# A change to a kernel

A Trainium2 kernel in raw Bass. Each change is traced through the code before it is run; then its result is given, and at the end why.

## The inputs

From the reference program:

~~~python
kernel_name = 'mk_conv_seq_d4_conv_nchw256_r4_002b4e'
~~~

The reference program's inputs, by name, type and shape:

~~~text
x: float32 [8, 64, 24, 24]
L0_conv_w_off: float32 [27, 64, 3, 3]
L0_conv_b_off: float32 [27]
L0_conv_w_dcn: float32 [64, 64, 3, 3]
L0_conv_b_dcn: float32 [64]
L0_conv_gamma: float32 [64]
L0_conv_beta: float32 [64]
L0_conv_running_mean: float32 [64]
L0_conv_running_var: float32 [64]
L1_conv_w_off: float32 [27, 64, 3, 3]
L1_conv_b_off: float32 [27]
L1_conv_w_conv: float32 [64, 64, 3, 3]
L1_conv_b_conv: float32 [64]
L1_conv_gamma: float32 [64]
L1_conv_beta: float32 [64]
L1_conv_run_mean: float32 [64]
L1_conv_run_var: float32 [64]
L2_conv_w1: float32 [64, 64, 3, 3]
L2_conv_w2: float32 [64, 64, 3, 3]
L2_conv_w_mask: float32 [1, 64, 1, 1]
L2_conv_b_mask: float32 [1]
L3_conv_w_q_right: float32 [1, 64]
L3_conv_w_v_right: float32 [32, 64]
L3_conv_w_up: float32 [64, 32]
L3_conv_b_up: float32 [64]
L3_conv_w_q_left: float32 [32, 64]
L3_conv_w_v_left: float32 [32, 64]
L3_conv_cr_wq: float32 [8, 64]
L3_conv_cr_bq: float32 [8]
L3_conv_cr_wk: float32 [8, 64]
L3_conv_cr_bk: float32 [8]
L3_conv_cr_wv: float32 [64, 64]
L3_conv_cr_bv: float32 [64]
L3_conv_gamma: float32 [1]
~~~

## The kernel

This version passes the check below. Parts that the changes do not touch are left out, as marked.

~~~python
import itertools
from contextlib import ExitStack
import numpy as np
from concourse import bass, mybir
ALU = mybir.AluOpType
ACT = mybir.ActivationFunctionType
AX = mybir.AxisListType.X
F32 = mybir.dt.float32
F16 = mybir.dt.float16
B, C, H, W = 8, 64, 24, 24
HW = H * W
PAIRS = B // 2
HP, WP = H + 2, W + 2
HALF = HW // 2
HR = H // 2
TAPS = 9
EPS = 1e-5
SIDE = 8
NT = H // SIDE
TILES = NT * NT
SCALE16 = 1024.0
REACH = (2, 1)
REACH_MARGIN = 0.01
GUARD = 8
G = 4
NG = H // G
GP = G * W
CQ = 8
# ... lines 29 to 38 left out
    first = max(0, cy * SIDE - REACH[l] - shift)
    last = min(H, cy * SIDE + SIDE + REACH[l] - shift)
# ... lines 41 to 52 left out
        self.sem = ctx.enter_context(nc.semaphore(name))
# ... lines 54 to 58 left out
class Ring:
# ... lines 60 to 65 left out
        for u, (item, _, _) in enumerate(items):
            total[u % n] += fills(item)
            self.place[item] = (u % n, total[u % n])
        self.before = {item: items[u - n][0] if u >= n else None for u, (item, _, _) in enumerate(items)}
        self.last = {u % n: item for u, (item, _, _) in enumerate(items)}
        assert len(self.place) == len(items)
        self.full = [Signal(nc, ctx, f"{name}{t}_full", total[t]) for t in range(n)]
    def tile(self, item):
        return self.tiles[self.place[item][0]]
# ... lines 75 to 80 left out
    def may_fill(self, i, item):
        if self.before[item] is None:
            return self.read[self.last[self.place[item][0]]][0](i, 0)
        return self.emptied(i, self.before[item])
# ... lines 85 to 97 left out
    for item in PREPARE:
# ... lines 99 to 101 left out
        elif item in kinds:
# ... lines 103 to 109 left out
def build(nc, a, out):
    ctx = ExitStack()
    with ctx:
        def sb(name, shape, dt=F32):
            return ctx.enter_context(nc.sbuf_tensor(name, shape, dt))
# ... lines 115 to 120 left out
        work_t = [ctx.enter_context(nc.psum_tensor(f"work{s}_ps", [128, 2, 512], F32)) for s in range(2)]
        att_t = [ctx.enter_context(nc.psum_tensor(f"att{s}_ps", [128, 512], F32)) for s in range(2)]
        ysum = ctx.enter_context(nc.psum_tensor("ysum", [128, 2, 512], F32))
        const = {n: sb(f"{n}_sb", list(v.shape), v.dtype) for n, v in a.items() if n != "x"}
        woff, boff, wdcn, bn = const["woff"], const["boff"], const["wdcn"], const["bn"]
        grid, unit, selp, sely, selx, part = (const[n] for n in ("grid", "unit", "selp", "sely", "selx", "part"))
        bnw = sb("bnw", [128, 2, 4])
        zero16 = sb("zero16", [128, 512], F16)
        xd = [sb(f"xd{n}", [128, 2, HW]) for n in range(2)]
        xpad = [sb(f"xpad{n}", [128, HP, WP]) for n in range(3)]
        hpad = sb("hpad", [128, HP, WP])
        mpad = sb("mpad", [128, HP, WP])
        coords = sb("coords", [96, HW])
        msk = sb("msk", [96, HW])
        off16 = sb("off16", [128, GUARD + HW + GUARD], F16)
        mask16 = sb("mask16", [128, GUARD + HW + GUARD], F16)
# ... lines 137 to 144 stand in the diff
        shared = sb("shared", [128, HP * W + 3 * HW])
        hmax = shared[:, 0:HP * W].rearrange("p (h w) -> p h w", w=W)
        dil, lgt, lgd = (shared[:, HP * W + n * HW:HP * W + (n + 1) * HW] for n in range(3))
        relu1 = dil
        c2 = lgd
        x3 = sb("x3", [128, HW])
        pl = [sb(f"pl{n}", [128, HW]) for n in range(2)]
        small = sb("small", [128, 24])
        reach = sb("reach", [64, 2, 32])
        wide = sb("wide", [1, 2], mybir.dt.int32)
        ublk = sb("ublk", [128, 128])
        xt = [sb(f"xt{n}", [128, HW]) for n in range(2)]
        xt.append(xt[0])
        xcol = x3[:]
        qs = sb("qs", [128, NG, GP])
        kraw = sb("kraw", [128, NG * W])
        ks = sb("ks", [128, NG, 4, W])
        vs = sb("vs", [GP, 2, NG, 128])
# ... lines 163 to 169 stand in the diff
        ow = pl
        mix = ow[0]
        ares = [xt[0], xt[1], sb("ares", [128, HW])]
        share = ares[2]
# ... lines 174 to 176 left out
        other_borders = ctx.enter_context(nc.semaphore("borders_set"))
# ... lines 178 to 180 left out
        x1_padded = sig("x1_padded", 4)
# ... lines 182 to 192 left out
        hatx_hi = sig("hatx_hi", 6)
# ... lines 194 to 198 left out
        wide_read = ctx.enter_context(nc.semaphore("wide_read"))
# ... lines 200 to 288 left out
        work = Ring(nc, ctx, "work", work_t, items, fills=lambda item: 4 if item[0] == "z" else 1)
# ... lines 290 to 301 left out
        att = Ring(nc, ctx, "att", att_t, items)
        n_first, n_const = len(FIRST), len(const) - len(FIRST)
        block = ctx.enter_context(nc.Block())
        NMX, SUM, RCP, XS, XR, CTX, SE, SA, SR, XM, XA, AVG, U, BUPN = 0, 2, 4, 6, 7, 8, 9, 10, 11, 12, 13, 14, 15, 16
# ... lines 306 to 317 left out
        def at(view, start, dims):
            return bass.AP(view.tensor, view.offset + start, [view.ap[0]] + [list(d) for d in dims])
        def y_summed(i, l):
            return prod_used(i, l * TAPS * 8)
        def half_rows(cy, l, ky):
            first, last = row_window(l, ky, cy)
# ... lines 324 to 337 left out
        def _(sp):
# ... lines 339 to 363 left out
        def z_copy(i, eng, copy, signal, l, t):
            item = ("z", l, t)
            eng.wait_ge(*work.filled(i, item))
            copy(zt[:, t, :].rearrange("p (j n) -> p j n", j=2),
                 work.tile(item)[:, :, 0:HALF]).then_inc(signal.sem, 1)
# ... lines 369 to 372 left out
        def n_x(l):
            return NT * H * width(l)
# ... lines 375 to 377 left out
        def _(pool):
            nc.gpsimd.memset(xpad[0][:], 0.0).then_inc(s_border, 1)
# ... lines 380 to 383 left out
            def convolve(i, between):
# ... lines 385 to 391 left out
                for l in range(2):
                    if l == 1:
                        pool.wait_ge(*x1_padded(i, 4))
                        for s in range(2):
                            copy(in_tiles(xd[1][s * C:(s + 1) * C, s, :]),
                                 by_tile(xpad[1][s * C:(s + 1) * C])).then_inc(xd1_ready.sem, 1)
                        pool.wait_ge(*xd1_ready(i, 2))
                    between(l * STEPS_PER_LAYER)
                    for kind, t in preparation(between, l, "ym"):
                        k = l * 3 + t
                        if kind == "y":
                            n, hat, hat16 = n_y(l, t), hatf_y[k % 2], haty[t]
                            pool.wait_ge(*haty_f(i, k + 1))
# ... lines 405 to 411 stand in the diff
            def attend(i, part, x=0):
                if part == "qkv":
                    pool.wait_ge(*xt_ready(i, max(2, x + 1)))
# ... lines 415 to 417 left out
                if part == "log":
# ... lines 419 to 423 left out
                    p_b = by_image(pr, 1).unsqueeze(2).broadcast_to([GP, 2 * NG, G, W])
                    k_b = const["blk"][:].unsqueeze(1).broadcast_to([GP, 2 * NG, G, W])
                    nc.gpsimd.tensor_tensor(pb[:, 1], p_b, k_b, ALU.mult).then_inc(pb_ready[1].sem, 1)
            run(pool, convolve, attend)
        @block.scalar
        def _(act):
# ... lines 430 to 436 stand in the diff
                for l in range(2):
                    act.wait_ge(*y_summed(i, l))
                    between(l * STEPS_PER_LAYER)
                    for kind, t in preparation(between, l, ("z", "y", "x", "exp", "mask")):
# ... lines 441 to 444 left out
                        if kind == "exp":
# ... lines 446 to 450 left out
                            nc.scalar.activation(msk[64:96, :], msk[64:96, :], ACT.Ln, bias=1.0).then_inc(mask_step.sem, 1)
# ... lines 452 to 454 left out
                        if kind == "y":
                            hat = hatf_y[k % 2]
                            n = n_y(l, t)
                            act.wait_ge(*work.filled(i, ("y", l, t)))
# ... lines 459 to 465 stand in the diff
                                                 scale=-SCALE16).then_inc(haty_f.sem, 1)
                        if kind == "x":
                            hat = hatf_x[k % 2]
                            n = n_x(l)
                            act.wait_ge(*work.filled(i, ("x", l, t)))
                            act.wait_ge(*hatx_done(i, max(0, k - 1)))
                            nc.scalar.activation(two(hat, n), work.tile(("x", l, t))[0:96, :, 0:n // 2],
# ... lines 473 to 476 left out
                    for k in range(TAPS):
                        item = ("hx", l, k)
                        n = n_x(l)
                        act.wait_ge(*work.filled(i, item))
                        act.wait_ge(*prod_ready(i, (l * TAPS + max(0, k - 2)) * NT))
                        nc.scalar.copy(hx[k % 3][:, 0:n].rearrange("p (x h n) -> p h x n", x=NT, h=2),
                                       work.tile(item)[:, :, 0:n // 2].rearrange("p h (x n) -> p h x n", x=NT)).then_inc(hx_ready.sem, 1)
                        between(step_tap(l, k))
                    act.wait_ge(*y_summed(i, l + 1))
                    for j in range(2):
                        for s in range(2):
# ... lines 488 to 490 left out
                            nc.scalar.activation(dst, grid3(ysum[j * C:(j + 1) * C, s, 0:HALF]), ACT.Relu,
                                                 bias=bnw[own, l, 3:4], scale=bnw[own, l, 2:3]).then_inc((x1_padded, y_read)[l].sem, 1)
            def softmax_exp(i, n, name):
                for h in range(2):
                    item = (name, h)
                    act.wait_ge(*att.filled(i, item))
                    nc.scalar.copy(pl[n][:, h * HALF:(h + 1) * HALF], att.tile(item)[:, 0:HALF]).then_inc(pl_ready[n].sem, 1)
# ... lines 498 to 500 left out
            def attend(i, part, x=0):
# ... lines 502 to 505 left out
                if part == "scale":
                    act.wait_ge(*att.filled(i, ("scale",)))
                    nc.scalar.activation(small[:, SE:SE + 1], att.tile(("scale",))[:, 0:1], ACT.Exp,
                                         bias=small[:, BUPN:BUPN + 1], scale=-1.0).then_inc(sc_exp.sem, 1)
# ... lines 510 to 512 left out
                    nc.scalar.activation(pl[1][:], pl[1][:], ACT.Ln, bias=1.0).then_inc(pp_step.sem, 1)
                    act.wait_ge(*pp_step(i, 2))
                    nc.scalar.activation(pl[1][:], pl[1][:], ACT.Exp, scale=-1.0).then_inc(pp_gate.sem, 1)
                if part == "qkv":
                    act.wait_ge(*att.filled(i, ("k", x)))
                    nc.scalar.activation(kraw[:], att.tile(("k", x))[:, 0:NG * W],
                                         ACT.Identity, bias=const["bk"][:, 0:1]).then_inc(k_raw.sem, 1)
                    for d in range(2):
                        for h in range(2):
                            item = ("v", x, d, h)
                            act.wait_ge(*att.filled(i, item))
                            nc.scalar.copy(vs[:, d, 3 * h:3 * h + 3, :],
                                           att.tile(item)[0:GP, 0:384].rearrange("p (g c) -> p g c", g=3)).then_inc(v_ready.sem, 1)
# ... lines 526 to 531 left out
                if part == "gap":
# ... lines 533 to 539 left out
                    nc.scalar.activation(share[:], share[:], ACT.Ln, bias=1.0).then_inc(g_step.sem, 1)
                if part == "turn":
                    for j in range(3):
                        item = ("p", x, 1, j)
                        act.wait_ge(*att.filled(i, item))
                        nc.scalar.copy(pt[:, 1, 4 * j:4 * j + 4, :],
                                       att.tile(item)[0:GP, 0:384].rearrange("p (g c) -> p g c", g=4)).then_inc(pt_ready[1].sem, 1)
                if part == "out":
                    act.wait_ge(*g_log(i, x + 1))
                    nc.scalar.activation(share[:], share[:], ACT.Exp).then_inc(g_ready.sem, 1)
                    for d in range(2):
                        for h in range(2):
# ... lines 552 to 558 left out
                            nc.scalar.activation(dst, src, ACT.Identity, bias=const["bv"][:, 0:1]).then_inc(o_ready.sem, 1)
            run(act, convolve, attend)
        @block.vector
        def _(dve):
# ... lines 563 to 569 stand in the diff
            v.tensor_scalar(bnw[:, :, 0], bn[:, :, 4], EPS, None, ALU.add).then_inc(s_bn, 1)
            dve.wait_ge(s_bn, 2)
            v.reciprocal(bnw[:, :, 0], bnw[:, :, 1]).then_inc(s_bn, 1)
            dve.wait_ge(s_bn, 3)
            v.tensor_tensor(bnw[:, :, 2], bnw[:, :, 0], bn[:, :, 1], ALU.mult).then_inc(s_bn, 1)
            dve.wait_ge(s_bn, 4)
            v.tensor_tensor(bnw[:, :, 1], bn[:, :, 0], bn[:, :, 3], ALU.subtract).then_inc(s_bn, 1)
            dve.wait_ge(s_bn, 5)
            v.tensor_tensor(bnw[:, :, 1], bnw[:, :, 1], bnw[:, :, 2], ALU.mult).then_inc(s_bn, 1)
            dve.wait_ge(s_bn, 6)
            v.tensor_tensor(bnw[:, :, 3], bnw[:, :, 1], bn[:, :, 2], ALU.add).then_inc(s_bn, 1)
# ... lines 581 to 587 stand in the diff
                ky, kx = divmod(k, 3)
                r0, r1 = row_window(l, ky, cy)
                n = width(l)
                bank, first = spread_at(l, ky, cy)
                out_view = prod[k % 2][cy][:, 0:NT * (r1 - r0) * n].rearrange("p (x r n) -> p x r n", x=NT, n=n)
                return v.tensor_tensor(out_view,
                                       at(work.tile(("hy", l, k))[:, bank, :], first + column(l, kx, 0)[0],
                                          [(SIDE, NT), (W, r1 - r0), (1, n)]),
# ... lines 596 to 611 left out
            def convolve_wide(i, l):
# ... lines 613 to 615 left out
                runs = dve.snap(wide_runs)
                batch = 0
                for h in range(2):
                    for k, c in itertools.product(range(3), range(NT)):
# ... lines 620 to 631 stand in the diff
                        if cy == 0:
                            for cx in range(NT):
                                v.tensor_copy(hx[0][:, cx * HALF:(cx + 1) * HALF], work_t[cx // 2][:, cx % 2, 0:HALF])
                            v.drain()
                        for cx in range(NT):
                            last = v.tensor_tensor(prod[0][cx][:, 0:HALF], work_t[1][:, 1, 0:HALF],
                                                   hx[0][:, cx * HALF:(cx + 1) * HALF], ALU.mult)
                        last.then_inc(wide_read, 1)
            def convolve(i, between):
                for l in range(2):
                    if l == 1:
                        w(x1_padded(i, 4))
                        for s in range(2):
                            v.tensor_copy(in_tiles(xd[1][(1 - s) * C:(2 - s) * C, s, :]),
                                          by_tile(xpad[1][s * C:(s + 1) * C])).then_inc(xd1_moved.sem, 1)
# ... lines 647 to 656 left out
                    v.tensor_copy(off16[0:64, GUARD:GUARD + HW], coords[0:64, :]).then_inc(offs_hi.sem, 1)
# ... lines 658 to 663 left out
                    for kind, t in preparation(between, l, ("z", "m", "log", "mask", "reach")):
# ... lines 665 to 682 left out
                        if kind == "mask":
                            w(mask_ready(i, l + 1))
                            v.tensor_scalar(mask16[64:96, GUARD:GUARD + HW], coords[64:96, :], MASK_SCALE, None,
                                            ALU.mult).then_inc(mask_hi.sem, 1)
                            w(mask_hi(i, l + 1))
                            v.scalar_tensor_tensor(out=mask16[96:128, GUARD:GUARD + HW], in0=coords[64:96, :], scalar=MASK_SCALE,
                                                   in1=mask16[64:96, GUARD:GUARD + HW],
                                                   op0=ALU.mult, op1=ALU.subtract).then_inc(mask_lo.sem, 1)
                        if kind == "m":
                            n = n_x(l)
                            k = l * 3 + t
                            item = ("m", l, t)
                            hat = hatf_x[k % 2]
                            w(work.filled(i, item))
                            w(hatx_f(i, k + 1))
# ... lines 698 to 704 stand in the diff
                    names = [f"dve_{name}_{nc.next_id()}" for name in ("wide", "narrow", "joined")]
                    is_wide = dve.value_load(wide[0:1, l:l + 1], min_val=0, max_val=1)
                    dve.br_cond(is_wide == 0, names[1], names[0]).branch_hint(hint)
# ... lines 708 to 727 left out
                v.tensor_tensor(rows(xpad[2], 0, H), rows(xpad[1], 0, H), grid3(relu1), ALU.add).then_inc(x2_ready.sem, 1)
                w(work.filled(i, ("gate",)))
                v.tensor_scalar(halves(lgt), work.tile(("gate",))[:, :, 0:HALF], const["bm"][:, 0:1], None,
                                ALU.add).then_inc(lgt_ready.sem, 1)
# ... lines 732 to 745 left out
                for h in range(2):
                    w(work.filled(i, ("conv1",)) if h else first_half(i, 3))
                    v.scalar_tensor_tensor(out=rows(hpad, h * HR, (h + 1) * HR),
                                           in0=grid3(work.tile(("conv1",))[:, h, 0:HALF]), scalar=0.0,
                                           in1=grid3(dil[:, h * HALF:(h + 1) * HALF]),
                                           op0=ALU.max, op1=ALU.mult).then_inc(h_ready.sem, 1)
                w(gate_ready(i, 1))
                for h in range(2):
                    w(work.filled(i, ("conv2",)) if h else first_half(i, 4))
                    v.scalar_tensor_tensor(out=grid3(c2[:, h * HALF:(h + 1) * HALF]),
                                           in0=grid3(work.tile(("conv2",))[:, h, 0:HALF]), scalar=0.0,
                                           in1=rows(mpad, h * HR, (h + 1) * HR),
                                           op0=ALU.max, op1=ALU.mult).then_inc(c2_relu.sem, 1)
                w(c2_relu(i, 2))
                v.tensor_tensor(grid3(c2), grid3(c2), rows(mpad, 0, H), ALU.mult).then_inc(c2_gated.sem, 1)
# ... lines 761 to 770 left out
            def attend(i, part, x=0):
# ... lines 772 to 779 left out
                    v.tensor_scalar(ublk[:], const["oneb"][:], small[:, U:U + 1], None, ALU.mult).then_inc(ublk_ready.sem, 1)
                if part == "pixel":
# ... lines 782 to 787 left out
                    v.tensor_tensor(small[:, XR:XR + 1], small[:, XS:XS + 1], small[:, RCP:RCP + 1],
                                    ALU.mult).then_inc(xs_ready.sem, 1)
                    softmax_max(i, 1)
                if part == "ctx":
# ... lines 792 to 796 left out
                    v.tensor_scalar(pl[1][:], pl[1][:], small[:, RCP + 1:RCP + 2], None, ALU.mult).then_inc(pp_ready.sem, 1)
                if part == "scale":
# ... lines 799 to 803 left out
                    v.tensor_scalar(xt[0][:], x3[:], small[:, SR:SR + 1], None, ALU.mult).then_inc(xt_ready.sem, 1)
                    w(pp_gate(i, 1))
                    v.tensor_tensor(xt[1][:], x3[:], pl[1][:], ALU.mult).then_inc(xt_ready.sem, 1)
                if part == "qkv":
# ... lines 808 to 815 left out
                    v.tensor_tensor(ks[:], kraw[:].rearrange("p (g v) -> p g v", g=NG).unsqueeze(2).broadcast_to([128, NG, 4, W]),
                                    const["kblk"][:].unsqueeze(1).broadcast_to([128, NG, 4, W]),
                                    ALU.mult).then_inc(k_ready.sem, 1)
                flat = es[:].rearrange("p g b v -> p (g b) v")
                probs = pr[:].rearrange("p g b v -> p (g b) v")
                if part == "energy":
                    for h in range(2):
                        item = ("e", x, h)
                        w(att.filled(i, item))
                        v.tensor_tensor(es[:, 3 * h:3 * h + 3].rearrange("p g b v -> p g (b v)"),
                                        att.tile(item)[0:GP, 0:HALF].rearrange("p (g n) -> p g n", g=3),
                                        const["emask"][:].unsqueeze(1).broadcast_to([GP, 3, 4 * W]), ALU.add).then_inc(e_ready.sem, 1)
# ... lines 828 to 837 left out
                if part == "log":
# ... lines 839 to 841 left out
                    v.tensor_tensor(probs, probs, st[:, 4, :].unsqueeze(2).broadcast_to([GP, 4 * NG, W]),
                                    ALU.mult).then_inc(p_norm.sem, 1)
                    w(p_norm(i, x + 1))
                    v.tensor_tensor(pb[:, 0], by_image(pr, 0).unsqueeze(2).broadcast_to([GP, 2 * NG, G, W]),
                                    const["blk"][:].unsqueeze(1).broadcast_to([GP, 2 * NG, G, W]),
# ... lines 847 to 853 stand in the diff
                        item = ("d", x, h)
                        w(att.filled(i, item))
                        v.tensor_copy(gap[:, h * HALF:(h + 1) * HALF], att.tile(item)[:, 0:HALF]).then_inc(d_ready.sem, 1)
                if part == "turn":
                    for j in range(3):
                        item = ("p", x, 0, j)
                        w(att.filled(i, item))
                        v.tensor_copy(pt[:, 0, 4 * j:4 * j + 4, :],
                                      att.tile(item)[0:GP, 0:384].rearrange("p (g c) -> p g c", g=4)).then_inc(pt_ready[0].sem, 1)
# ... lines 863 to 865 left out
                if part == "mix":
# ... lines 867 to 870 left out
                    v.tensor_tensor(mix[:], mix[:], share[:], ALU.mult).then_inc(m_mul.sem, 1)
# ... lines 872 to 874 left out
                    v.scalar_tensor_tensor(out=ares[x][:], in0=mix[:], scalar=const["gamma"][:, 0:1], in1=xt[x][:],
                                           op0=ALU.mult, op1=ALU.add).then_inc(a_ready.sem, 1)
# ... lines 877 to 879 left out
            run(dve, convolve, attend)
        @block.tensor
        def _(pe):
# ... lines 883 to 889 stand in the diff
                    mm(tile[:, b, :], zero16[:, 0:128], zero16[:], start=True, stop=True)
            wide_runs = pe.alloc_register("wide_runs_pe")
            pe.reg_mov(wide_runs, 0)
            def conv(i, item, weights, src, m, inputs):
                w(work.may_fill(i, item))
                for h in range(2):
                    w(inputs[h])
                    for k in range(TAPS):
                        r = k // 3 + h * HR
                        last = mm(work.tile(item)[0:m, h, 0:HALF], weights[:, k, :],
                                  src[:, r:r + HR, k % 3:k % 3 + W], start=(k == 0), stop=(k == TAPS - 1))
                    if h == 0:
                        last.then_inc(first_half.sem, 1)
                last.then_inc(work.full_sem(item), 1)
            def spread_x(i, l, k):
# ... lines 905 to 909 left out
                for h in range(2):
                    last = mm(work.tile(item)[:, h, 0:n], selx[:, ky, :], hatx[kx][:, h * n:(h + 1) * n], start=True, stop=True)
                last.then_inc(work.full_sem(item), 1)
            def spread_y(i, l, k, cys):
# ... lines 914 to 919 left out
                for cy in cys:
                    r0, r1 = row_window(l, ky, cy)
                    n = (r1 - r0) * W
                    first = sum(e - f for f, e in row_windows(l, ky)[:cy]) * W
                    bank, c0 = spread_at(l, ky, cy)
                    last = mm(work.tile(item)[:, bank, c0:c0 + n], sely[:, kx, :], haty[ky][:, first:first + n],
                              start=True, stop=True, skip_group_check=True)
                last.then_inc(work.full_sem(item) if 1 in cys else hy_first.sem, 1)
            def add_up(l, k, cys):
# ... lines 929 to 933 left out
                for cx in range(NT):
                    c0, ca, cb = column(l, kx, cx)
                    for cy, j, a0, a1 in jobs:
                        r0, r1 = row_window(l, ky, cy)
                        for s in range(2):
                            own = slice(s * C, (s + 1) * C)
                            last = mm(at(ysum[j * C:(j + 1) * C, s, :], (a0 - j * HR) * W + ca, [(W, a1 - a0), (1, cb - ca)]),
                                      zt[own, NT * cy + cx, k * C:(k + 1) * C],
                                      at(prod[k % 2][cy][own, :], (cx * (r1 - r0) + a0 - r0) * n + ca - c0,
                                         [(n, a1 - a0), (1, cb - ca)]),
# ... lines 944 to 949 stand in the diff
                w(hx_ready(i, (l + 1) * TAPS))
                def coordinates(tile, select, src, first, h):
                    return mm(tile, select, src[first:128, GUARD + h * HALF:GUARD + (h + 1) * HALF], start=True, stop=True)
                for h in range(2):
                    for k, c in itertools.product(range(3), range(NT)):
                        if batch:
                            w((wide_read, runs * WIDE_BATCHES + batch))
                        coordinates(work_t[0][0:96, 0, 0:HALF], selp[:, 3 * k + c, :], off16, 0, h).then_inc(wide_full, 1)
                        batch += 1
                    for k, c in itertools.product(range(3), range(NT)):
                        w((wide_read, runs * WIDE_BATCHES + batch))
                        coordinates(work_t[0][0:96, 0, 0:HALF], selp[:, 9 + 3 * k + c, :], off16, 0, h)
                        coordinates(work_t[0][0:96, 1, 0:HALF], selp[64:128, 18 + k, :], mask16, 64, h).then_inc(wide_full, 1)
                        batch += 1
                    for k, cy in itertools.product(range(TAPS), range(NT)):
# ... lines 965 to 974 left out
                        pe.nop(nofuse=True)
                        for cx in range(NT):
                            for s in range(2):
                                own = slice(s * C, (s + 1) * C)
                                last = mm(ysum[h * C:(h + 1) * C, s, 0:HALF], zt[own, NT * cy + cx, k * C:(k + 1) * C],
                                          prod[0][cx][own, 0:HALF], start=False, stop=True, skip_group_check=True)
                                if h == 1 and k == TAPS - 1 and cy == NT - 1 and cx == NT - 1:
                                    last.then_inc(prod_used.sem, TAPS * 4)
# ... lines 983 to 988 stand in the diff
                        w((loaded, 16 * n_const))
                    between(l * STEPS_PER_LAYER)
                    hint = pe.mark_branch_hint_location()
                    for kind, t in preparation(between, l, "zyxm"):
                        item = (kind, l, t)
                        tile = work.tile(item)
                        if kind == "z":
                            if t == 0:
                                if l == 0:
                                    w(x_loaded(i, 64))
# ... lines 999 to 1006 stand in the diff
                                    pixels = xd[l][own, s, t * SIDE * SIDE:(t + 1) * SIDE * SIDE]
# ... lines 1008 to 1014 stand in the diff
                            for cy, (r0, r1) in enumerate(row_windows(l, t)):
                                end = first + (r1 - r0) * W
                                for b in range(2):
# ... lines 1018 to 1024 stand in the diff
                            w(coords_ready(i, l + 1))
# ... lines 1026 to 1038 stand in the diff
                    if l == 0:
                        w(y_read(i, 0))
                    else:
                        w(x1_padded(i, 4))
# ... lines 1043 to 1048 stand in the diff
                    w(reach_flag(i, l + 1))
                    pe.nop(nofuse=True)
                    names = [f"pe_{name}_{nc.next_id()}" for name in ("wide", "narrow", "joined")]
                    is_wide = pe.value_load(wide[0:1, l:l + 1], min_val=0, max_val=1)
                    pe.br_cond(is_wide == 0, names[1], names[0]).branch_hint(hint)
                    with nc.body(names[0], valid_engines=[pe.engine]):
                        for k in range(TAPS):
                            pe.sem_inc(hy_first.sem, 1)
                            pe.sem_inc(work.full_sem(("hy", l, k)), 1)
# ... lines 1058 to 1063 left out
                    with nc.body(names[1], valid_engines=[pe.engine]):
                        spread_y(i, l, 0, (0, 2))
                        spread_y(i, l, 0, (1,))
                        for k in range(TAPS):
# ... lines 1068 to 1072 left out
                            if k + 1 < TAPS:
                                spread_y(i, l, k + 1, (1,))
                            w(prod_ready(i, (l * TAPS + k) * NT + 3))
                            add_up(l, k, (1,))
# ... lines 1077 to 1082 stand in the diff
                    last = mm(work.tile(("gate",))[:, h, 0:HALF], const["wm"][:],
                              xpad[2][:, 1 + h * HR:1 + (h + 1) * HR, 1:W + 1], start=True, stop=True)
                last.then_inc(work.full_sem(("gate",)), 1)
                conv(i, ("conv1",), const["w1"], xpad[2], 128, [x2_ready(i, 1)] * 2)
                conv(i, ("conv2",), const["w2"], hpad, 128, [h_ready(i, 2)] * 2)
            def one(i, item, lhsT, rhs, m):
                w(att.may_fill(i, item))
                mm(att.tile(item)[0:m, 0:rhs.shape[-1]], lhsT, rhs, start=True, stop=True).then_inc(att.full_sem(item), 1)
            def attend(i, part, x=0):
# ... lines 1092 to 1110 left out
                if part == "qkv":
# ... lines 1112 to 1115 left out
                    for h in range(2):
                        item = ("q", x, h)
                        w(att.may_fill(i, item))
                        for r in range(G):
                            for d in range(2):
                                dst = att.tile(item)[64 * d:64 * d + 64, 0:HALF].rearrange("p (g r n) -> p g r n", g=3, r=G)
                                last = mm(dst[:, :, r, :], const["wq"][:, r, :], views[d][:, 3 * h:3 * h + 3, r, :],
                                          start=True, stop=True, skip_group_check=True)
                        last.then_inc(att.full_sem(item), 1)
                    item = ("k", x)
                    w(att.may_fill(i, item))
                    for r in range(G):
                        for d in range(2):
                            last = mm(att.tile(item)[64 * d:64 * d + 64, 0:NG * W].rearrange("p (g n) -> p g n", g=NG),
                                      const["wk"][:, r, :], views[d][:, :, r, :], start=(r == 0), stop=(r == G - 1),
                                      skip_group_check=True)
                    last.then_inc(att.full_sem(item), 1)
                    w(xcol_ready(i, x + 1))
                    for d, h in dh:
                        item = ("v", x, d, h)
                        w(att.may_fill(i, item))
                        for g in range(3):
                            last = mm(att.tile(item)[0:GP, g * 128:(g + 1) * 128], (src, xcol)[d][:, (3 * h + g) * GP:(3 * h + g + 1) * GP], const["wv"][:],
                                      start=True, stop=True, skip_group_check=True)
                        last.then_inc(att.full_sem(item), 1)
                if part == "energy":
                    w(q_ready(i, 2 * x + 2))
                    w(k_ready(i, x + 1))
                    for h in range(2):
                        item = ("e", x, h)
                        w(att.may_fill(i, item))
                        for g in range(3):
                            last = mm(att.tile(item)[0:GP, g * 4 * W:(g + 1) * 4 * W], qs[:, 3 * h + g, :],
# ... lines 1149 to 1155 left out
                if part == "gap":
                    w(lset_ready(i, x + 1))
                    for h in range(2):
# ... lines 1159 to 1163 left out
                        last = mm(sums, const["pick"][:, 1, :],
                                  lset[:].rearrange("p g (r n) -> p n g r", r=G)[:, h * HR:(h + 1) * HR],
                                  start=False, stop=True)
                        last.then_inc(att.full_sem(item), 1)
                if part == "turn":
                    for s in range(2):
                        w(pb_ready[s](i, x + 1))
                        for j in range(3):
                            item = ("p", x, s, j)
                            w(att.may_fill(i, item))
                            for q in range(4):
                                last = nc.tensor.transpose(att.tile(item)[0:GP, q * GP:(q + 1) * GP],
                                                           pb[:, s, 4 * j + q].rearrange("p r v -> p (r v)"), const["ident"][:])
                            last.then_inc(att.full_sem(item), 1)
                if part == "out":
# ... lines 1179 to 1181 left out
                    for d, h in dh:
                        item = ("o", x, d, h)
                        w(att.may_fill(i, item))
                        for g in range(3):
                            for s in range(2):
                                j = 3 * h + g
                                last = mm(att.tile(item)[s * C:(s + 1) * C, g * GP:(g + 1) * GP],
                                          vs[:, d, j, s * C:(s + 1) * C], pt[:, s, 2 * j + d, :],
                                          start=True, stop=True, skip_group_check=True)
                        last.then_inc(att.full_sem(item), 1)
# ... lines 1192 to 1203 left out
        for block, part in enumerate((t[..., 0:18:2], t[..., 1:18:2], t[..., 18:27])):
            out[s, :, :, 32 * block + 9 * s:32 * block + 9 * s + 9] = part
    return out.reshape(2 * C, TAPS, 96)
def offset_bias(b):
    out = np.zeros(96, np.float32)
    for s in range(2):
        for block, part in enumerate((b[0:18:2], b[1:18:2], b[18:27])):
            out[32 * block + 9 * s:32 * block + 9 * s + 9] = part
    return out
def group_weights(w):
    out = np.zeros((2, C, G, 2, G, CQ), np.float32)
    for s in range(2):
# ... lines 1216 to 1228 stand in the diff
            for c in range(NT):
                for kind, shift, index, u in ((0, ky, 3 * ky + c, kx), (1, kx, 9 + 3 * kx + c, ky)):
                    own = selp[:, index, u, :, s]
# ... lines 1232 to 1234 left out
                    own[one] = 2.0 * (shift - 1 - SIDE * c - np.arange(SIDE))
            selp[64 + 9 * s + k, 18 + kx, ky, :, s] = 1.0 / MASK_SCALE
            selp[96 + 9 * s + k, 18 + kx, ky, :, s] = 1.0 / MASK_SCALE
    sely = np.zeros((3, 2, 2, SIDE, 3, 2, SIDE, SIDE), np.float16)
    selx = np.zeros((3, 2, 2, SIDE, 3, 2, SIDE, SIDE), np.float16)
# ... lines 1240 to 1242 left out
    part = np.zeros((3, 2, 2 * SIDE, 3), np.float32)
# ... lines 1244 to 1253 left out
    pick = np.zeros((NG, 2, 2, 2, 2, C), np.float32)
    kblk = np.zeros((2, 2, G * CQ, 2, 2, W), np.float32)
    for s in range(2):
        for d in range(2):
            pick[:, d, s, d, s, :] = 1 - 2 * d
            kblk[d, s, :, d, s, :] = 1.0
    gblk = np.repeat(np.eye(NG, dtype=np.float32), 4, axis=0)
    oneb = np.zeros((2, C, 2, C), np.float32)
    for s in range(2):
# ... lines 1263 to 1272 stand in the diff
    from concourse.bass_utils import run_bass_kernel_spmd
    p = {n: np.asarray(v) for n, v in inputs.items()}
    def norm(l, names):
        return np.stack([np.concatenate([p[f"L{l}_conv_{n}"]] * 2) for n in names], axis=1)
    def spread(v):
        return diagonal(np.broadcast_to(v.reshape(C, 1), (C, C)), C, C)
    bq = np.zeros((2, G, CQ, G, W), np.float32)
# ... lines 1280 to 1283 left out
    arrays = {
# ... lines 1285 to 1297 left out
        "bq": np.tile(bq.reshape(2 * G * CQ, GP), (2, 1)), "bk": np.tile(p["L3_conv_cr_bk"], 4 * G)[:, None],
# ... lines 1299 to 1309 left out
~~~

## The check

Each version is built for the chip and then run in the instruction-level simulator with its race detector on. The run must end, and the outputs must be finite and agree with the reference within bounds. A version can fail by a data race, a semaphore race, a deadlock, NaN or inf, wrong values, a read of memory that it has not written, or a refusal by the build. The simulator fills memory that was never written with NaN and refuses most reads of bytes that still belong to an earlier tile.

## Change 1, to the kernel above

~~~diff
--- before.py
+++ after.py
@@ -137,8 +137,8 @@
         y_most = x_most = NT * H * width(0)
         hatf_y = [sb(f"hatf_y{n}", [96, y_most]) for n in range(2)]
         hatf_x = [sb(f"hatf_x{n}", [96, x_most]) for n in range(2)]
-        haty = [sb(f"haty{n}", [96, y_most], F16) for n in range(3)]
-        hatx = [sb(f"hatx{n}", [96, x_most], F16) for n in range(3)]
+        haty = [sb(f"haty{n}", [128, y_most], F16) for n in range(3)]
+        hatx = [sb(f"hatx{n}", [128, x_most], F16) for n in range(3)]
         hx = [sb(f"hx{n}", [128, x_most]) for n in range(3)]
         zt = sb("zt", [128, TILES, TAPS * C])
         prod = [[sb(f"prod{n}{cy}", [128, NT * width(0) * width(0)]) for cy in range(NT)] for n in range(2)]
@@ -163,7 +163,7 @@
         es = sb("es", [GP, NG, 4, W])
         pr = sb("pr", [GP, NG, 4, W])
         st = sb("st", [GP, 5, 4 * NG])
-        lset = sb("lset", [4 * NG, NG, GP])
+        lset = sb("lset", [128, NG, GP])
         pb = sb("pb", [GP, 2, 2 * NG, G, W])
         pt = shared[0:GP, 0:4 * NG * GP].rearrange("p (s j n) -> p s j n", s=2, j=2 * NG)
         gap = sb("gap", [128, HW])
@@ -405,7 +405,7 @@
                         else:
                             n, hat, hat16 = n_x(l), hatf_x[k % 2], hatx[t]
                             pool.wait_ge(*hatx_hi(i, k + 1))
-                        nc.gpsimd.tensor_tensor(hat16[:, 0:n], hat[:, 0:n], hat16[:, 0:n],
+                        nc.gpsimd.tensor_tensor(hat16[0:96, 0:n], hat[:, 0:n], hat16[0:96, 0:n],
                                                 ALU.subtract).then_inc((haty_done if kind == "y" else hatx_done).sem, 1)
                     for k in range(TAPS):
                         between(step_tap(l, k))
@@ -430,7 +430,7 @@
             act.wait_ge(s_bn, 1)
             nc.scalar.activation(bnw[:, :, 1], bnw[:, :, 0], ACT.Sqrt).then_inc(s_bn, 1)
             act.wait_ge(s_bn, 8)
-            act.wait_ge(other_borders, 7)
+            act.wait_ge(other_borders, 14)
             nc.scalar.preload_act_table_set("natural_log_exp_and_others")
             act.wait_ge(loaded, 16 * n_const)
             def convolve(i, between):
@@ -459,7 +459,7 @@
                             act.wait_ge(*haty_done(i, max(0, k - 1)))
                             nc.scalar.activation(two(hat, n), y_view(work.tile(("y", l, t)), l, t), ACT.Abs).then_inc(dist_y.sem, 1)
                             act.wait_ge(*dist_y(i, k + 1))
-                            nc.scalar.activation(haty[t][:, 0:n], hat[:, 0:n], ACT.Relu, bias=part[:, 2:3],
+                            nc.scalar.activation(haty[t][0:96, 0:n], hat[:, 0:n], ACT.Relu, bias=part[:, 2:3],
                                                  scale=part[:, 1:2]).then_inc(haty_hi.sem, 1)
                             act.wait_ge(*haty_hi(i, k + 1))
                             nc.scalar.activation(hat[:, 0:n], hat[:, 0:n], ACT.Relu, bias=unit[:, 0:1],
@@ -563,7 +563,7 @@
             def w(pair):
                 dve.wait_ge(*pair)
             v = nc.vector
-            for buf in (xpad[1], xpad[2], hpad, zero16, off16, mask16):
+            for buf in (xpad[1], xpad[2], hpad, zero16, off16, mask16, *haty, *hatx, lset):
                 v.memset(buf[:], 0.0).then_inc(other_borders, 1)
             v.memset(mpad[:], MASKED).then_inc(other_borders, 1)
             dve.wait_ge(first_loaded, 16 * n_first)
@@ -581,7 +581,7 @@
             v.tensor_scalar(small[:, BUPN:BUPN + 1], const["bup"][:], -1.0, None, ALU.mult).then_inc(s_bn, 1)
             v.memset(reach[:], 0.0).then_inc(s_bn, 1)
             dve.wait_ge(s_bn, 9)
-            dve.wait_ge(other_borders, 7)
+            dve.wait_ge(other_borders, 14)
             wide_runs = dve.alloc_register("wide_runs_dve")
             dve.reg_mov(wide_runs, 0)
             def multiply(i, l, k, cy):
@@ -620,12 +620,12 @@
                         batch += 1
                         w((wide_full, runs * WIDE_BATCHES + batch))
                         wide_hat(work_t[0][0:96, 0, 0:HALF], hatf_y[0][:, 0:HALF],
-                                 haty[k][:, c * HALF:(c + 1) * HALF]).then_inc(wide_read, 1)
+                                 haty[k][0:96, c * HALF:(c + 1) * HALF]).then_inc(wide_read, 1)
                     for k, c in itertools.product(range(3), range(NT)):
                         batch += 1
                         w((wide_full, runs * WIDE_BATCHES + batch))
                         wide_hat(work_t[0][0:96, 0, 0:HALF], hatf_x[0][:, 0:HALF],
-                                 hatx[k][:, c * HALF:(c + 1) * HALF], work_t[0][0:96, 1, 0:HALF]).then_inc(wide_read, 1)
+                                 hatx[k][0:96, c * HALF:(c + 1) * HALF], work_t[0][0:96, 1, 0:HALF]).then_inc(wide_read, 1)
                     for k, cy in itertools.product(range(TAPS), range(NT)):
                         batch += 1
                         w((wide_full, runs * WIDE_BATCHES + batch))
@@ -698,7 +698,7 @@
                             v.tensor_tensor(two(hat, n), work.tile(item)[0:96, :, 0:n // 2], two(hat, n),
                                             ALU.mult).then_inc(hatx_m.sem, 1)
                             w(hatx_m(i, k + 1))
-                            v.tensor_scalar(hatx[t][:, 0:n], hat[:, 0:n], part[:, 0:1], None, ALU.mult).then_inc(hatx_hi.sem, 1)
+                            v.tensor_scalar(hatx[t][0:96, 0:n], hat[:, 0:n], part[:, 0:1], None, ALU.mult).then_inc(hatx_hi.sem, 1)
                     w((loaded, 16 * n_const))
                     w(reach_flag(i, l + 1))
                     dve.nop(nofuse=True)
@@ -847,7 +847,7 @@
                                     ALU.mult).then_inc(pb_ready[0].sem, 1)
                 if part == "lse":
                     w(att.filled(i, ("lse", x)))
-                    v.tensor_tensor(lset[:], att.tile(("lse", x))[0:4 * NG, 0:GP].unsqueeze(1).broadcast_to([4 * NG, NG, GP]),
+                    v.tensor_tensor(lset[0:4 * NG], att.tile(("lse", x))[0:4 * NG, 0:GP].unsqueeze(1).broadcast_to([4 * NG, NG, GP]),
                                     const["gblk"][:].unsqueeze(2).broadcast_to([4 * NG, NG, GP]), ALU.mult).then_inc(lset_ready.sem, 1)
                 if part == "gap":
                     for h in range(2):
@@ -883,7 +883,7 @@
             mm = nc.tensor.matmul
             def w(pair):
                 pe.wait_ge(*pair)
-            w((other_borders, 7))
+            w((other_borders, 14))
             w((first_loaded, 16 * n_first))
             for tile in work_t:
                 for b in range(2):
@@ -944,6 +944,12 @@
                                       start=False, stop=True, skip_group_check=True)
                             if cx == NT - 1:
                                 last.then_inc(prod_used.sem, 1)
+            def select(first, n):
+                return at(selp[first:128, n, :], 0, [(1, 128)])
+            def keep_busy(i, item, n):
+                w(work.may_fill(i, item))
+                for _ in range(n):
+                    mm(work.tile(item)[:, 0, :], zero16[:, 0:128], zero16[:], start=True, stop=True)
             def convolve_wide(i, l):
                 runs = pe.snap(wide_runs)
                 batch = 0
@@ -983,6 +989,8 @@
                 assert batch == WIDE_BATCHES
             def convolve(i, between):
                 for l in range(2):
+                    if l == 1:
+                        keep_busy(i, ("offsets", l), 5)
                     conv(i, ("offsets", l), woff[:, l], xpad[l], 96,
                          [x_padded(i, 2)] * 2 if l == 0 else [x1_padded(i, 4)] * 2)
                     if l == 0:
@@ -999,8 +1007,7 @@
                                 else:
                                     w(xd1_ready(i, 2))
                                     w(xd1_moved(i, 2))
-                            w(work.may_fill(i, item))
-                            pe.nop(nofuse=True)
+                            keep_busy(i, item, 1)
                             for s in range(2):
                                 for j in range(2):
                                     own = slice(j * C, (j + 1) * C)
@@ -1008,7 +1015,7 @@
                                     mm(tile[s * C:(s + 1) * C, j, 0:HALF], pixels, wdcn[own, l, j * HALF:(j + 1) * HALF],
                                        start=True, stop=True).then_inc(work.full_sem(item), 1)
                             continue
-                        w(work.may_fill(i, item))
+                        keep_busy(i, item, 1)
                         if kind == "y":
                             w(coords_ready(i, l + 1))
                             first, half = 0, n_y(l, t) // 2
@@ -1018,7 +1025,7 @@
                                     f, e = max(first, b * half), min(end, (b + 1) * half)
                                     if f < e:
                                         p0 = GUARD + r0 * W + f - first
-                                        last = mm(tile[0:96, b, f - b * half:e - b * half], selp[:, 3 * t + cy, :],
+                                        last = mm(tile[:, b, f - b * half:e - b * half], select(0, 3 * t + cy),
                                                   off16[:, p0:p0 + e - f], start=True, stop=True, skip_group_check=True)
                                 first = end
                         if kind == "x":
@@ -1026,13 +1033,13 @@
                             n = HR * width(l)
                             for h in range(2):
                                 for cx in range(NT):
-                                    last = mm(tile[0:96, h, cx * n:(cx + 1) * n], selp[:, 9 + 3 * t + cx, :],
+                                    last = mm(tile[:, h, cx * n:(cx + 1) * n], select(0, 9 + 3 * t + cx),
                                               at(off16[:], GUARD + h * HALF + column(l, t, cx)[0], [(W, HR), (1, width(l))]),
                                               start=True, stop=True, skip_group_check=True)
                         if kind == "m":
                             w(mask_lo(i, l + 1))
                             for h in range(2):
-                                last = mm(tile[0:96, h, 0:n_x(l) // 2], selp[64:128, 18 + t, :],
+                                last = mm(tile[:, h, 0:n_x(l) // 2], select(64, 18 + t),
                                           at(mask16[64:128, :], GUARD + h * HALF + column(l, t, 0)[0],
                                              [(SIDE, NT), (W, HR), (1, width(l))]), start=True, stop=True)
                         last.then_inc(work.full_sem(item), 1)
@@ -1043,6 +1050,7 @@
                     for s in range(2):
                         mm(ysum[:, s, 0:HALF], zero16[:, 0:128], zero16[:, 0:HALF], start=True, stop=True)
                     spread_x(i, l, 0)
+                    keep_busy(i, ("hy", l, 0), 6)
                     w(haty_done(i, l * 3 + 3))
                     w(z_act(i, (l + 1) * len(Z_ACT)))
                     w(z_dve(i, (l + 1) * len(Z_DVE)))
@@ -1077,6 +1085,7 @@
                             between(step_tap(l, k))
                         pe.br(names[2])
                     nc.switch_bb(names[2])
+                keep_busy(i, ("gate",), 5)
                 w(x2_ready(i, 1))
                 w(work.may_fill(i, ("gate",)))
                 for h in range(2):
@@ -1216,13 +1225,15 @@
         for r in range(G):
             out[s, :, r, s, r, :] = w.T
     return out.reshape(2 * C, G, 2 * G * CQ)
+def rows128(v):
+    return np.concatenate([v, np.zeros((128 - v.shape[0],) + v.shape[1:], v.dtype)])
 def shape_constants():
     one, number = 32 + 2 * TAPS, {0: 33 + 2 * TAPS, 1: 34 + 2 * TAPS}
     grid = np.zeros((96, H, W), np.float32)
     grid[one] = 0.5
     grid[number[0]] = np.arange(H)[:, None] / GRID_SCALE
     grid[number[1]] = np.arange(W)[None, :] / GRID_SCALE
-    selp = np.zeros((128, 21, 3, 2, 2, SIDE), np.float16)
+    selp = np.zeros((128, 22, 3, 2, 2, SIDE), np.float16)
     for k in range(TAPS):
         ky, kx = divmod(k, 3)
         for s in range(2):
@@ -1263,10 +1274,10 @@
         oneb[s, :, s, :] = 1.0
     return {
         "grid": grid.reshape(96, HW), "bounds": bounds, "unit": np.full((96, 1), SCALE16, np.float32),
-        "selp": selp.reshape(128, 21, 96), "sely": sely.reshape(96, 3, 128), "selx": selx.reshape(96, 3, 128),
+        "selp": selp.reshape(128, 22, 96), "sely": rows128(sely.reshape(96, 3, 128)), "selx": rows128(selx.reshape(96, 3, 128)),
         "part": part.reshape(96, 3),
         "emask": emask.reshape(GP, 4 * W), "blk": blk.reshape(GP, G, W), "ident": np.eye(GP, dtype=np.float32),
-        "pick": pick.reshape(4 * NG, 2, 128), "kblk": kblk.reshape(128, 4, W), "gblk": gblk, "oneb": oneb.reshape(128, 128),
+        "pick": rows128(pick.reshape(4 * NG, 2, 128)), "kblk": kblk.reshape(128, 4, W), "gblk": gblk, "oneb": oneb.reshape(128, 128),
     }
 def kernel(**inputs):
     import concourse.bacc as bacc
~~~

### Trace

1. The hunks, in order.
- `haty`, `hatx`: 96 to 128 partitions, fp16.
- `lset`: `4 * NG` = 24 to 128 partitions.
- GpSimd subtract: `hat16` sliced to `0:96`.
- ScalarE: `other_borders` wait 7 to 14; `haty[t]` write sliced to `0:96`.
- VectorE: seven more memsets (`*haty, *hatx, lset`) on `other_borders`; its wait 7 to 14; `wide_hat`, `hatx[t]` and `lset` outputs sliced.
- TensorE: wait 7 to 14; new `select` (128 columns of `selp`) and `keep_busy` (zero matmuls into bank 0 of a `work` tile).
- `keep_busy` before `("offsets", 1)`, before each z, y, x, m fill, for `("hy", l, 0)` and for `("gate",)`; the z branch loses `pe.nop(nofuse=True)`.
- y, x, m matmuls write 128 PSUM partitions.
- Host: `selp` gets 22 entries; `sely`, `selx`, `pick` are zero-padded to 128 rows.

2. `other_borders` count. The loop now has 6 + 3 + 3 + 1 = 13 memsets, and `mpad` adds one: 14. The old count was 6 + 1 = 7, which equals the old constant. All increments come from VectorE, and the three printed waits ask for the full 14, so only the last increment meets them.

3. SBUF space. The allocator reserves a tensor's bytes on all 128 partitions, so `haty`, `hatx`, `lset`, `sely`, `selx`, `pick` cost nothing more per partition. `selp` grows by 96 × 2 = 192 bytes, too small to sum.

4. Rows 96 to 127 of `haty`, `hatx` and rows 24 to 127 of `lset`. Readers are `mm(..., selx[:, ky, :], hatx[kx][:, ...])`, `mm(..., sely[:, kx, :], haty[ky][:, ...])` and `mm(sums, const["pick"][:, 1, :], lset[:]...)`; both operands now have 128 rows. The only writer of the extra rows is the memset, and `w((other_borders, 14))` opens the TensorE program. Zero weights meet zero data, so the sums are unchanged. Do later writers of rows 0 to 95 follow the memset? ScalarE and VectorE wait for 14. GpSimd waits on `haty_f` or `hatx_hi`, raised by those two engines after their waits. The spread matmuls of the wide path (lines 965 to 974) and the first `pick` matmul are left out.

5. Operand shapes. GpSimd: `hat16[0:96, 0:n]` with `hat[:, 0:n]`, 96 partitions each, SBUF only. `lset[0:4 * NG]` is [24, 6, 96], equal to both broadcasts, with one PSUM input. `hatx[t][0:96, 0:n]` matches `hat` and `part` at 96 rows.

6. `select`. `at(selp[first:128, n, :], 0, [(1, 128)])` keeps dim 0 and reads 128 elements along the row from n × 96. Largest n is 18 + 2 = 20: elements 1920 to 2047 of a row of 22 × 96 = 2112, in bounds, and the constant load covers the whole tensor. For m, `select(64, ...)` and `mask16[64:128]` both start at partition 64 with 64 rows; the output is 128 partitions from 0. Output partitions 96 to 127 hold finite products of the next entry. The printed readers take `[0:96]`; `y_view` is left out. Each matmul has `start=True, stop=True` on its own columns; the Trainium skill, "PSUM — Partial Sum Buffer", states that the first-matmul flag clears bits and leaves data, so neighbouring columns survive.

7. `keep_busy` for z, y, x, m. It runs `w(work.may_fill(i, item))` first, the same wait that stood there, then writes zeros over bank 0, 512 fp32 columns, exactly one bank. The real matmuls follow with `start=True`. The Trainium skill, "TensorE: Matmul & The Clock Gate", states that matmuls start and end in program order, so the real values land last and the increment on the last one covers the zero write. For z the four matmuls each increment `full_sem` (4 per fill); the one for `s = 1, j = 0` in bank 0 is among them. The removed `pe.nop` carried no wait of its own: `xd1_ready`, `xd1_moved` and `may_fill` remain, now followed by the zero matmul.

8. `keep_busy` for `("offsets", 1)` and `("gate",)`. Both wait on `may_fill` of the item TensorE fills next, and the same wait followed in `conv` and after `w(x2_ready(i, 1))`. Can the earlier position block? The gate's `may_fill` now precedes `x2_ready`; both were needed before the first gate matmul, and no increment stands between the two waits. In `conv`, `may_fill` was already first. No increment is delayed past a new dependency. After the wide path, VectorE's last reads of `work_t` precede its `wide_read` increments, which TensorE waits for before the final `ysum` matmuls; those lines are partly left out.

9. `keep_busy(i, ("hy", l, 0), 6)`. It follows `spread_x(i, l, 0)`, which fills `("hx", l, 0)`. With two slots and `u % n` placement, `("hy", l, 0)` either follows `("hx", l, 0)` or precedes it by one; the item list (lines 200 to 288) is left out. `spread_x` comes first in program order, and each `may_fill` names the item two places back.
- Item two back is then the last preparation item, read by ScalarE or VectorE in their preparation loops, which come before `w(reach_flag(i, l + 1))` and the branch on VectorE.
- Those reads wait on `work.filled` of preparation items, all incremented by TensorE earlier in its program, so the new wait can be met.
- The slot differs from that of `("hx", l, 0)`, so the ScalarE copy `hx[0]` reads another tensor's banks.

10. Same call, later accesses to that bank. Narrow path: `spread_y` rewrites its columns with `start=True`; `multiply` reads after `hy_first` or `full_sem`, raised by later matmuls. Wide path: `pe.sem_inc(hy_first.sem, 1)` and `pe.sem_inc(work.full_sem(("hy", l, k)), 1)` are sequencer increments and do not by themselves prove the zero matmuls complete. Does anyone read that bank on them? The printed wide code reads `work_t` only after `wide_full`, attached to matmuls issued later. In the wide path the zero writes precede every `coordinates` matmul, so they destroy no live data. The waiters of the sequencer increments in the wide branch are left out.

11. Accumulation state. `ysum` is zeroed by `start=True` matmuls on its own banks, and `add_up` accumulates there. `keep_busy` touches only `work` tiles, so it clears no bits of `ysum`. In `conv`, bank 0 restarts at `k == 0` after the zero writes.

12. Weighing. Counts agree, shapes agree, padded rows have a writer before their first read, and values are unchanged. No printed line shows a fault. The riskiest new access is the early zero write into the slot of `("hy", l, 0)`; `w(work.may_fill(i, item))` in `keep_busy` orders it after the previous reader, and matmul order places it before the refill. What remains open includes any GpSimd wait on `other_borders`, the item list, `y_view`, the wide-path spreads, and the builder's handling of waits without the nop. The forecast is a pass.

Verdict before the run: it passes the check (chance of passing: 80 in 100).

### Result

The version passed the check.

## Why change 1 passed

A near version failed with a data race:

~~~text
PsumBankConflict: PSUM bank conflict (core 0): Activation READ(ysum) and the earlier PE WRITE(ysum) both use PSUM bank 7, partitions 0-31, and nothing orders them: the earlier instruction is PE instruction #413 and engine Activation is only synchronized with PE instructions through #403.
Prior Instruction I-7869 :  PE Matmult out=[dt.float32@ysum_set+800:[[1024, 128], [1, 224]]] in=[dt.float16@zero16_set+288:[[512, 128], [1, 224]], dt.float16@zero16_set:[[512, 128], [1, 128]]] start_tensor_calc=False stop_tensor_calc=True tile_size=(128, 128) tile_position=(0, 0) 
[cut]
~~~

From that version to this one (the hunks that bear on the fault; 5 others are left out):

~~~diff
--- before.py
+++ after.py
@@ -947,7 +947,8 @@
             def select(first, n):
                 return at(selp[first:128, n, :], 0, [(1, 128)])
-            def keep_busy(n):
+            def keep_busy(i, item, n):
+                w(work.may_fill(i, item))
                 for _ in range(n):
-                    mm(ysum[:, 1, HALF:512], zero16[:, 0:128], zero16[:, HALF:512], start=False, stop=True, skip_group_check=True)
+                    mm(work.tile(item)[:, 0, :], zero16[:, 0:128], zero16[:], start=True, stop=True)
             def convolve_wide(i, l):
                 runs = pe.snap(wide_runs)
@@ -990,5 +991,5 @@
                 for l in range(2):
                     if l == 1:
-                        keep_busy(10)
+                        keep_busy(i, ("offsets", l), 5)
                     conv(i, ("offsets", l), woff[:, l], xpad[l], 96,
                          [x_padded(i, 2)] * 2 if l == 0 else [x1_padded(i, 4)] * 2)
@@ -1088,5 +1086,5 @@
                         pe.br(names[2])
                     nc.switch_bb(names[2])
-                keep_busy(10)
+                keep_busy(i, ("gate",), 5)
                 w(x2_ready(i, 1))
                 w(work.may_fill(i, ("gate",)))
~~~

The filler matmuls were the most exposed new access. In this version `keep_busy` opens with `w(work.may_fill(i, item))` and writes `work.tile(item)[:, 0, :]`, a slot whose last reader has signalled and which TensorE fills next.

The near version's `keep_busy` had no wait and wrote `ysum[:, 1, HALF:512]`. The message prints that matmul: `zero16_set+288`, 224 columns (512 − 288), output offset 800 (512 + 288), `start_tensor_calc=False`. `work_t` takes four banks and `att_t` two, so `ysum[:, 1, :]` is likely bank 7, as the message names.

ScalarE reads `ysum[j * C:(j + 1) * C, s, 0:HALF]` after `act.wait_ge(*y_summed(i, l + 1))`, which covers TensorE only up to the last `prod_used` increment (likely the message's #403). The filler is #413, ten later: likely the tenth of a `keep_busy(10)`. The message does not say which call; two with that count are printed.

The columns are disjoint (0 to 287 against 288 to 511). The Trainium skill, "PSUM — Partial Sum Buffer", states that two engines on one bank and quadrant collide even on disjoint columns, giving an error status and wrong reads; the message agrees.

The ScalarE read also stands in the passing kernel. There the next printed TensorE write to `ysum`, the zeroing matmul, follows `w(y_read(i, 0))` or `w(x1_padded(i, 4))`, both raised by that read.

On a chip. No chip run of this version is shown, and a pass in the simulator leaves that open.

The trace in hindsight. Step 7 decided it: `may_fill` precedes the zero write, and the skill's matmul order puts the real values last. Steps 8 to 11 extended this to the other calls and placed the fillers outside `ysum`, the tensor of the near version's conflict. The counts hold: 13 + 1 = 14 increments, elements 1920 to 2047 of 2112, 192 bytes.

Step 9 rested on the left-out item list; steps 4, 6, 8 and 10 rested partly on left-out lines. The pass settles, for the simulator run, that the ring order, `y_view` and the removed nop cause no fault. It does not show that the wide branch was taken.

To carry over. When dummy matmuls are added to keep TensorE busy, find the PSUM bank each one writes and the wait that orders it against every ScalarE or VectorE access to that bank and quadrant. Unused columns of a bank that another engine is reading are not free space.
